# Four-head self-attention with residual projection and ReLU over 2048 sequences

A Trainium2 kernel in raw Bass, and a series of changes to it. Each change is traced through the code, then its result is given.

The kernel works through N = 256 bodies of eight sequences, each body being four tiles of two 64-token sequences, in N + 2 pipelined steps that every engine runs from its own program. The tensor engine transposes x, forms the four projections from F32R high and low parts, and computes scores, transposed probabilities and weighted values in PSUM. The scalar engine copies PSUM into qk, vr and probs_t and applies Exp, the vector engine splits x, takes row maxima, subtracts them and normalizes, and GpSimd adds the residual and applies the ReLU. The sync engine loads x, stores y and copies the opposite partition half of vr into v_rows. vr has four buffers and v_rows, attn and y have two, and explicit semaphores, counted by body or half body once the setup is done, order the handovers.

## The reference

~~~python
import numpy as np
import jax
import jax.numpy as jnp
def _softmax(x, axis=-1):
    return jax.nn.softmax(x, axis=axis)
def _gelu(x):
    return jax.nn.gelu(x, approximate=True)
def _silu(x):
    return jax.nn.silu(x)
def _sigmoid(x):
    return jax.nn.sigmoid(x)
def _layernorm(x, axis=-1, eps=1e-05):
    m = jnp.mean(x, axis=axis, keepdims=True)
    v = jnp.var(x, axis=axis, keepdims=True)
    return (x - m) / jnp.sqrt(v + eps)
def _scatter_add(tgt, idx, src, axis=0):
    return tgt.at[idx].add(src)
def _segment_sum(src, seg, n):
    return jax.ops.segment_sum(src, seg, n)
kernel_name = 'mk_rec_standalone_d1_rec_r8_585824'
def setup_inputs(seed: int=0):
    np.random.seed(seed)
    _w = jnp.asarray
    def _rec_inputs():
        import jax
        import jax.numpy as jnp
        _rk = jax.random.key(seed)
        r_x = -0.000154596 + 0.999967 * jax.random.normal(jax.random.fold_in(_rk, 1), (2048, 64, 128), jnp.float32)
        return r_x
    r_x = _rec_inputs()
    def _L0_rec_setup():
        import jax, jax.numpy as jnp
        import numpy as np
        B, F, E = (2048, 64, 128)
        ATT_D, HEADS = (32, 4)
        def _split_heads(t):
            b, f, _ = t.shape
            return t.reshape(b, f, HEADS, ATT_D).transpose(2, 0, 1, 3)
        key = jax.random.key(seed)
        k0, k1, k2, k3, k4 = jax.random.split(key, 5)
        return {'x': jax.random.normal(k0, (B, F, E), dtype=jnp.float32), 'W_query': jax.random.normal(k1, (E, ATT_D * HEADS), dtype=jnp.float32) * 0.05, 'W_key': jax.random.normal(k2, (E, ATT_D * HEADS), dtype=jnp.float32) * 0.05, 'W_value': jax.random.normal(k3, (E, ATT_D * HEADS), dtype=jnp.float32) * 0.05, 'W_res': jax.random.normal(k4, (E, ATT_D * HEADS), dtype=jnp.float32) * 0.05}
    _L0_rec_all = _L0_rec_setup()
    _L0_rec_in = {k: v for k, v in _L0_rec_all.items() if k in ('W_query', 'W_key', 'W_value', 'W_res')}
    del _L0_rec_all
    return {'r_x': r_x, 'L0_rec_W_query': _L0_rec_in['W_query'], 'L0_rec_W_key': _L0_rec_in['W_key'], 'L0_rec_W_value': _L0_rec_in['W_value'], 'L0_rec_W_res': _L0_rec_in['W_res']}
def reference(r_x, L0_rec_W_query, L0_rec_W_key, L0_rec_W_value, L0_rec_W_res):
    import jax
    import jax.numpy as jnp
    def _L0_rec_ref(x, W_query, W_key, W_value, W_res):
        import jax, jax.numpy as jnp
        import numpy as np
        B, F, E = (2048, 64, 128)
        ATT_D, HEADS = (32, 4)
        def _split_heads(t):
            b, f, _ = t.shape
            return t.reshape(b, f, HEADS, ATT_D).transpose(2, 0, 1, 3)
        q = _split_heads(jnp.einsum('bfe,ed->bfd', x, W_query))
        k = _split_heads(jnp.einsum('bfe,ed->bfd', x, W_key))
        v = _split_heads(jnp.einsum('bfe,ed->bfd', x, W_value))
        scores = jnp.einsum('hbqd,hbkd->hbqk', q, k)
        attn = jax.nn.softmax(scores, axis=-1)
        out = jnp.einsum('hbqk,hbkd->hbqd', attn, v)
        out = out.transpose(1, 2, 0, 3).reshape(x.shape[0], x.shape[1], HEADS * ATT_D)
        out = out + jnp.einsum('bfe,ed->bfd', x, W_res)
        return jax.nn.relu(out)
    y = _L0_rec_ref(r_x, L0_rec_W_query, L0_rec_W_key, L0_rec_W_value, L0_rec_W_res)
    return y
_drawn_inputs = setup_inputs
def setup_inputs(seed=0):
    import zlib
    import numpy as np
    out = dict(_drawn_inputs(seed))
    spreads = {}
    factors = {}
    for name, (base, spread) in spreads.items():
        noise = np.random.default_rng([zlib.crc32(name.encode()), seed]).standard_normal(out[name].shape)
        drawn = base * np.exp(spread * noise) if base else spread * noise
        out[name] = jnp.asarray(drawn.astype(out[name].dtype))
    for name, factor in factors.items():
        out[name] = (out[name] * factor).astype(out[name].dtype)
    return out
~~~

## The kernel

This version passes the check below.

~~~python
from contextlib import ExitStack
import concourse.bass as bass
from concourse import mybir
F32 = mybir.dt.float32
F32R = mybir.dt.float32r
ALU = mybir.AluOpType
ACT = mybir.ActivationFunctionType
AX_X = mybir.AxisListType.X
P = 128
HEADS = 4
D = 32
F = 64
PAIRS = 2
SEQS = 2
TILES = 4
HALF = 2
BANK = 512
TOK = TILES * P
HTOK = HALF * P
VW = D + 1
OW = D + 2
O_AT = TILES * F
RING = 4
def attention_program(nc, x, w_query, w_key, w_value, w_res, out):
    B, _, E = x.shape
    COLS = HEADS * D
    assert E == P and COLS == P and x.shape[1] == F and F * SEQS == P
    N = B // (SEQS * TILES)
    assert N * SEQS * TILES == B and N % RING == 0 and N >= 3 * RING
    x_bodies = x.rearrange("(n u s) f e -> n (s f) u e", u=TILES, s=SEQS)
    out_bodies = out.rearrange("(n u s) f e -> n (s f) u e", u=TILES, s=SEQS)
    with ExitStack() as ctx:
        def sb(name, shape, dt=F32):
            return ctx.enter_context(nc.sbuf_tensor(name, shape, dt))
        def banks(name, n=1):
            return ctx.enter_context(nc.psum_tensor(name, [P, n * BANK], F32))
        def sem(name):
            return ctx.enter_context(nc.semaphore(name))
        ident = sb("ident", [P, P])
        w_raw = sb("w_raw", [P, 4, COLS])
        w_hi = sb("w_hi", [P, 4, COLS], F32R)
        w_lo = sb("w_lo", [P, 4, COLS], F32R)
        x_in = sb("x_in", [P, 2, TILES, E])
        x_hi = [sb(f"x_hi{n}", [P, TOK], F32R) for n in range(RING)]
        x_lo = [sb(f"x_lo{n}", [P, TOK], F32R) for n in range(RING)]
        y = sb("y", [P, 2, TILES, COLS])
        qk = sb("qk", [P, 2, 2, HTOK])
        vr = [sb(f"vr{n}", [P, 2, 4, HALF, PAIRS, VW]) for n in range(RING)]
        v_rows = [sb(f"v_rows{n}", [P, 2, HALF, PAIRS, VW]) for n in range(2)]
        row_max = sb("row_max", [P, HEADS * TILES])
        shifted = sb("shifted", [P, TILES, HEADS, F])
        probs = sb("probs", [P, TILES, HEADS, F])
        probs_t = sb("probs_t", [P, 2, HALF * PAIRS, P])
        inv_sum = sb("inv_sum", [P, HEADS, TILES])
        attn = sb("attn", [P, 2, TILES, HEADS, D])
        ps_so = banks("ps_so", HEADS)
        ps_x, ps_qk, ps_vr, ps_pt = banks("ps_x"), banks("ps_qk"), banks("ps_vr"), banks("ps_pt")
        w_loaded = sem("w_loaded")
        x_loaded = [sem(f"x_loaded{n}") for n in range(2)]
        y_stored = [sem(f"y_stored{n}") for n in range(2)]
        v_moved = [sem(f"v_moved{n}") for n in range(2)]
        ident_zero, ident_ready = sem("ident_zero"), sem("ident_ready")
        ones_ready = sem("ones_ready")
        whi_ready, wlo_ready = sem("whi_ready"), sem("wlo_ready")
        xt_done, xhi_ready, xlo_ready = sem("xt_done"), sem("xhi_ready"), sem("xlo_ready")
        s_done, max_ready, shifted_ready, probs_ready = sem("s_done"), sem("max_ready"), sem("shifted_ready"), sem("probs_ready")
        o_done, inv_ready, attn_ready, y_ready = sem("o_done"), sem("inv_ready"), sem("attn_ready"), sem("y_ready")
        qk_done, qk_ready = sem("qk_done"), sem("qk_ready")
        vr_done, vr_ready = sem("vr_done"), sem("vr_ready")
        pt_done, pt_ready, sum_ready = sem("pt_done"), sem("pt_ready"), sem("sum_ready")
        block = ctx.enter_context(nc.Block())
        def run(step):
            for i in range(N + 2):
                step(i, i % RING)
        def has(i):
            return 0 <= i < N
        def halves(i, a):
            return i * 2 + a + 1
        def dma_count(i, n, each):
            return (i - n % 2) * (8 * each) + 16 * each
        @block.sync
        def _(sp):
            def load(i, n):
                sp.dma_start(x_in[:, n % 2], x_bodies[i]).then_inc(x_loaded[n % 2], 16)
            def step(i, n):
                if has(i + 4):
                    sp.wait_ge(xt_done, i + 3)
                    load(i + 4, n)
                if has(i):
                    sp.wait_ge(vr_ready, halves(i, 1))
                    if has(i - 2):
                        sp.wait_ge(o_done, i - 1)
                    for j in range(2):
                        other = slice((1 - j) * F, (2 - j) * F)
                        sp.dma_start(
                            v_rows[n % 2][j * F:(j + 1) * F].rearrange("k a t p d -> k a (t p d)"),
                            vr[n][other, :, j].rearrange("k a t p d -> k a (t p d)"),
                        ).then_inc(v_moved[n % 2], 16)
                if has(i - 2):
                    sp.wait_ge(y_ready, i - 1)
                    sp.dma_start(out_bodies[i - 2], y[:, n % 2]).then_inc(y_stored[n % 2], 16)
            for i in range(4):
                if i >= 2:
                    sp.wait_ge(xt_done, i - 1)
                load(i, i)
            run(step)
            for n in range(2):
                sp.wait_ge(y_stored[n], 8 * N)
        @block.gpsimd
        def _(pool):
            def step(i, n):
                if has(i - 2):
                    pool.wait_ge(attn_ready, i - 1)
                    if has(i - 4):
                        pool.wait_ge(y_stored[n % 2], dma_count(i - 4, n, 1))
                    for a in range(2):
                        nc.gpsimd.tensor_tensor(
                            y[:, n % 2, a * HALF:(a + 1) * HALF].rearrange("k t (p j d) -> k j (t p) d", j=2, d=D),
                            attn[:, n % 2, a * HALF:(a + 1) * HALF].rearrange("k t (p j) d -> k j (t p) d", j=2),
                            vr[(n + 2) % RING][:, a, 2:4, :, :, 0:D].rearrange("k j t p d -> k j (t p) d"),
                            ALU.add).then_inc(sum_ready, 1)
                    pool.wait_ge(sum_ready, halves(i - 2, 1))
                    nc.gpsimd.tensor_scalar(y[:, n % 2], y[:, n % 2], 0.0, None, ALU.max).then_inc(y_ready, 1)
            nc.gpsimd.memset(ident[:, :], 0.0).then_inc(ident_zero, 1)
            for n in range(RING):
                last = nc.gpsimd.memset(vr[n][:, :, :, :, :, :], 1.0)
            last.then_inc(ones_ready, 1)
            pool.wait_ge(ident_zero, 1)
            nc.gpsimd.affine_select(out=ident[:, :], in_=ident[:, :], compare_op=ALU.not_equal, fill=1.0, base=0,
                                    pattern=[[-1, P]], channel_multiplier=1).then_inc(ident_ready, 1)
            run(step)
        @block.tensor
        def _(pe):
            def transpose_x(i, n):
                pe.wait_ge(x_loaded[n % 2], dma_count(i, n, 1))
                if has(i - 1):
                    pe.wait_ge(xlo_ready, i)
                for u in range(TILES):
                    last = nc.tensor.transpose(ps_x[:, u * P:(u + 1) * P], x_in[:, n % 2, u, :], ident[:, :])
                last.then_inc(xt_done, 1)
            def project_qk(i, n, a):
                pe.wait_ge(xlo_ready, i + 1)
                if a == 1 or has(i - 1):
                    pe.wait_ge(qk_ready, halves(i, a) - 1)
                tok = slice(a * HTOK, (a + 1) * HTOK)
                for w in range(2):
                    ps = ps_qk[:, w * HTOK:(w + 1) * HTOK]
                    nc.tensor.matmul(ps, w_hi[:, w, :], x_hi[n][:, tok], start=True, stop=False)
                    nc.tensor.matmul(ps, w_lo[:, w, :], x_hi[n][:, tok], start=False, stop=False)
                    last = nc.tensor.matmul(ps, w_hi[:, w, :], x_lo[n][:, tok], start=False, stop=True)
                last.then_inc(qk_done, 1)
            def project_vr(i, n, a):
                if a == 1 or has(i - 1):
                    pe.wait_ge(vr_ready, halves(i, a) - 1)
                w_vr_hi = w_hi[:, 2:4, :].rearrange("p w c -> p (w c)")
                w_vr_lo = w_lo[:, 2:4, :].rearrange("p w c -> p (w c)")
                for t in range(HALF):
                    ps = ps_vr[:, t * 2 * COLS:(t + 1) * 2 * COLS]
                    tok = slice((a * HALF + t) * P, (a * HALF + t + 1) * P)
                    nc.tensor.matmul(ps, x_hi[n][:, tok], w_vr_hi, start=True, stop=False)
                    nc.tensor.matmul(ps, x_hi[n][:, tok], w_vr_lo, start=False, stop=False)
                    last = nc.tensor.matmul(ps, x_lo[n][:, tok], w_vr_hi, start=False, stop=True)
                last.then_inc(vr_done, 1)
            def score(i):
                pe.wait_ge(qk_ready, halves(i, 1))
                for u in range(TILES):
                    for s in range(SEQS):
                        for h in range(HEADS):
                            a, b = u // HALF, u % HALF * SEQS + s
                            rows, at = slice(h * D, (h + 1) * D), h * BANK + u * F
                            last = nc.tensor.matmul(
                                ps_so[s * F:(s + 1) * F, at:at + F], qk[rows, a, 0, b * F:(b + 1) * F],
                                qk[rows, a, 1, b * F:(b + 1) * F], start=True, stop=True)
                last.then_inc(s_done, 1)
            def transpose_probs(i, a):
                if a == 1 or has(i - 1):
                    pe.wait_ge(pt_ready, halves(i, a) - 1)
                for t in range(HALF):
                    for p in range(PAIRS):
                        c, pair = t * PAIRS + p, probs[:, a * HALF + t, p * 2:p * 2 + 2, :].rearrange("q j f -> q (j f)")
                        last = nc.tensor.transpose(ps_pt[:, c * P:(c + 1) * P], pair, ident[:, :])
                last.then_inc(pt_done, 1)
            def weigh_values(i, n, a):
                pe.wait_ge(pt_ready, halves(i, a))
                if a == 0:
                    pe.wait_ge(v_moved[n % 2], dma_count(i, n, 2))
                for t in range(HALF):
                    for p in range(PAIRS):
                        for j in range(2):
                            for s in range(SEQS):
                                rows = slice(j * F, (j + 1) * F)
                                at = (p * 2 + j) * BANK + O_AT + (a * HALF + t) * OW
                                v = vr[n][rows, a, j, t, p, :] if s == j else v_rows[n % 2][rows, a, t, p, :]
                                last = nc.tensor.matmul(
                                    ps_so[s * F:(s + 1) * F, at:at + VW],
                                    probs_t[rows, a, t * PAIRS + p, s * F:(s + 1) * F],
                                    v, start=True, stop=True)
                return last
            def step(i, n):
                if 0 < i <= N:
                    pe.wait_ge(shifted_ready, i)
                if has(i - 3):
                    pe.wait_ge(attn_ready, i - 2)
                if has(i - 2):
                    weigh_values(i - 2, (n + 2) % RING, 0)
                    weigh_values(i - 2, (n + 2) % RING, 1).then_inc(o_done, 1)
                if has(i):
                    score(i)
                if has(i - 1):
                    pe.wait_ge(probs_ready, i)
                    transpose_probs(i - 1, 0)
                if has(i + 1):
                    project_qk(i + 1, (n + 1) % RING, 0)
                if has(i):
                    project_vr(i, n, 0)
                if has(i - 1):
                    transpose_probs(i - 1, 1)
                if has(i + 1):
                    project_qk(i + 1, (n + 1) % RING, 1)
                if has(i + 2):
                    transpose_x(i + 2, n)
                if has(i):
                    project_vr(i, n, 1)
            pe.wait_ge(ident_ready, 1)
            transpose_x(0, 0)
            pe.wait_ge(wlo_ready, 1)
            project_qk(0, 0, 0)
            project_qk(0, 0, 1)
            transpose_x(1, 1)
            run(step)
        @block.scalar
        def _(act):
            def copy_qk(i, a):
                act.wait_ge(qk_done, halves(i, a))
                if has(i - 1):
                    act.wait_ge(s_done, i)
                nc.scalar.copy(qk[:, a].rearrange("p w t -> p (w t)"), ps_qk[:, :]).then_inc(qk_ready, 1)
            def copy_vr(i, n, a):
                act.wait_ge(vr_done, halves(i, a))
                if has(i - 4):
                    act.wait_ge(v_moved[n % 2], dma_count(i - 4, n, 2))
                    act.wait_ge(o_done, i - 3)
                    act.wait_ge(sum_ready, halves(i - 4, a))
                nc.scalar.copy(
                    vr[n][:, a, :, :, :, 0:D],
                    ps_vr[:, :].rearrange("k (t j p d) -> k j t p d", t=HALF, j=4, p=PAIRS)).then_inc(vr_ready, 1)
            def copy_pt(i, a):
                act.wait_ge(pt_done, halves(i, a))
                if has(i - 1):
                    act.wait_ge(o_done, i)
                nc.scalar.copy(probs_t[:, a].rearrange("p c q -> p (c q)"), ps_pt[:, :]).then_inc(pt_ready, 1)
            def step(i, n):
                if has(i - 1):
                    copy_pt(i - 1, 0)
                if has(i + 1):
                    copy_qk(i + 1, 0)
                if has(i):
                    copy_vr(i, n, 0)
                if has(i - 1):
                    copy_pt(i - 1, 1)
                if has(i + 1):
                    copy_qk(i + 1, 1)
                if has(i):
                    act.wait_ge(shifted_ready, i + 1)
                    if has(i - 1):
                        act.wait_ge(pt_done, halves(i - 1, 1))
                    nc.scalar.activation(probs[:, :].rearrange("q u h f -> q (u h f)"),
                                         shifted[:, :].rearrange("q u h f -> q (u h f)"),
                                         ACT.Exp).then_inc(probs_ready, 1)
                    copy_vr(i, n, 1)
            for w, weight in enumerate((w_query, w_key)):
                act.dma_start(w_raw[:, w, :], weight).then_inc(w_loaded, 16)
            for w, weight in ((2, w_value), (3, w_res)):
                for j in range(2):
                    act.dma_start(w_raw[:, w, j * F:(j + 1) * F].rearrange("e (p d) -> e p d", p=PAIRS),
                                  weight.rearrange("e (p j d) -> e j p d", p=PAIRS, j=2)[:, j]).then_inc(w_loaded, 16)
            act.wait_ge(w_loaded, 96)
            nc.scalar.copy(w_hi[:, :, :], w_raw[:, :, :]).then_inc(whi_ready, 1)
            act.wait_ge(ones_ready, 1)
            copy_qk(0, 0)
            copy_qk(0, 1)
            run(step)
        @block.vector
        def _(dve):
            def split_x(i, n):
                dve.wait_ge(xt_done, i + 1)
                if has(i - 4):
                    dve.wait_ge(vr_done, halves(i - 4, 1))
                nc.vector.tensor_copy(x_hi[n][:, :], ps_x[:, :]).then_inc(xhi_ready, 1)
                dve.wait_ge(xhi_ready, i + 1)
                nc.vector.tensor_tensor(x_lo[n][:, :], ps_x[:, :], x_hi[n][:, :].bitcast(F32),
                                        ALU.subtract).then_inc(xlo_ready, 1)
            def step(i, n):
                bank = ps_so[:, :].rearrange("q (h c) -> q h c", h=HEADS)
                scores = bank[:, :, 0:O_AT].rearrange("q h (u f) -> q h u f", f=F)
                heads = bank[:, :, O_AT:O_AT + TILES * OW].rearrange("q h (u d) -> q h u d", d=OW)
                if has(i):
                    dve.wait_ge(s_done, i + 1)
                    nc.vector.reduce_max(row_max[:, :].rearrange("q (h u) -> q h u", h=HEADS), scores,
                                         AX_X).then_inc(max_ready, 1)
                    dve.wait_ge(max_ready, i + 1)
                    if has(i - 1):
                        dve.wait_ge(probs_ready, i)
                    nc.vector.tensor_tensor(shifted[:, :].rearrange("q u h f -> q h u f"), scores,
                                            row_max[:, :].rearrange("q (h u) -> q h u", h=HEADS).unsqueeze(3)
                                            .to_broadcast([P, HEADS, TILES, F]),
                                            ALU.subtract).then_inc(shifted_ready, 1)
                if has(i - 2):
                    dve.wait_ge(o_done, i - 1)
                    nc.vector.reciprocal(inv_sum[:, :, :], heads[:, :, :, D]).then_inc(inv_ready, 1)
                    dve.wait_ge(inv_ready, i - 1)
                    if has(i - 4):
                        dve.wait_ge(sum_ready, halves(i - 4, 1))
                    nc.vector.tensor_tensor(
                        attn[:, n % 2].rearrange("q u h d -> q h u d"), heads[:, :, :, 0:D],
                        inv_sum[:, :, :].unsqueeze(3).to_broadcast([P, HEADS, TILES, D]),
                        ALU.mult).then_inc(attn_ready, 1)
                if has(i + 2):
                    split_x(i + 2, (n + 2) % RING)
            dve.wait_ge(whi_ready, 1)
            nc.vector.tensor_tensor(w_lo[:, :, :], w_raw[:, :, :], w_hi[:, :, :].bitcast(F32),
                                    ALU.subtract).then_inc(wlo_ready, 1)
            split_x(0, 0)
            split_x(1, 1)
            run(step)
_INS = ["r_x", "L0_rec_W_query", "L0_rec_W_key", "L0_rec_W_value", "L0_rec_W_res"]
def kernel(**inputs):
    import numpy as _np
    import concourse.bacc as _bacc
    from concourse import mybir as _mybir
    from concourse.bass_utils import run_bass_kernel_spmd as _run
    nc = _bacc.Bacc("TRN2", target_bir_lowering=False, num_devices=1)
    arrays, args = {}, []
    for name in _INS:
        a = _np.ascontiguousarray(inputs[name])
        arrays[f"in_{name}_dram"] = a
        args.append(nc.dram_tensor(f"in_{name}_dram", a.shape, _mybir.dt.from_np(a.dtype), kind="ExternalInput").ap())
    shape = inputs["r_x"].shape
    out = nc.dram_tensor("out_0_dram", shape, _mybir.dt.float32, kind="ExternalOutput").ap()
    attention_program(nc, *args, out)
    r = _run(nc, [arrays], core_ids=[0])
    return r.results[0]["out_0_dram"]
~~~

## The check

Each version is built for the chip and then run in the instruction-level simulator with its race detector on. The run must end, and the outputs must be finite and agree with the reference within bounds. A version can fail by a data race (a PSUM bank conflict among them), a semaphore race, a deadlock, NaN or inf, wrong values, a read of memory that it has not written, or a refusal by the build. The simulator fills memory that was never written with NaN and refuses most reads of bytes that still belong to an earlier tile.

## Change 1, to the kernel above

~~~diff
--- before.py
+++ after.py
@@ -64,6 +64,7 @@
         whi_ready, wlo_ready = sem("whi_ready"), sem("wlo_ready")
         xt_done, xhi_ready, xlo_ready = sem("xt_done"), sem("xhi_ready"), sem("xlo_ready")
         s_done, max_ready, shifted_ready, probs_ready = sem("s_done"), sem("max_ready"), sem("shifted_ready"), sem("probs_ready")
+        v_moved = sem("v_moved")
         o_done, inv_ready, attn_ready, y_ready = sem("o_done"), sem("inv_ready"), sem("attn_ready"), sem("y_ready")
         qk_done, qk_ready = sem("qk_done"), sem("qk_ready")
         vr_done, vr_ready = sem("vr_done"), sem("vr_ready")
@@ -86,16 +87,6 @@
                 if has(i + 4):
                     sp.wait_ge(xt_done, i + 3)
                     load(i + 4, n)
-                if has(i):
-                    sp.wait_ge(vr_ready, halves(i, 1))
-                    if has(i - 2):
-                        sp.wait_ge(o_done, i - 1)
-                    for j in range(2):
-                        other = slice((1 - j) * F, (2 - j) * F)
-                        sp.dma_start(
-                            v_rows[n % 2][j * F:(j + 1) * F].rearrange("k a t p d -> k a (t p d)"),
-                            vr[n][other, :, j].rearrange("k a t p d -> k a (t p d)"),
-                        ).then_inc(v_moved[n % 2], 16)
                 if has(i - 2):
                     sp.wait_ge(y_ready, i - 1)
                     sp.dma_start(out_bodies[i - 2], y[:, n % 2]).then_inc(y_stored[n % 2], 16)
@@ -121,6 +112,16 @@
                             ALU.add).then_inc(sum_ready, 1)
                     pool.wait_ge(sum_ready, halves(i - 2, 1))
                     nc.gpsimd.tensor_scalar(y[:, n % 2], y[:, n % 2], 0.0, None, ALU.max).then_inc(y_ready, 1)
+                if has(i):
+                    pool.wait_ge(vr_ready, halves(i, 1))
+                    if has(i - 2):
+                        pool.wait_ge(o_done, i - 1)
+                    for j in range(2):
+                        other = slice((1 - j) * F, (2 - j) * F)
+                        last = nc.gpsimd.tensor_copy(
+                            v_rows[n % 2][j * F:(j + 1) * F].rearrange("k a t p d -> k a (t p d)"),
+                            vr[n][other, :, j].rearrange("k a t p d -> k a (t p d)"))
+                    last.then_inc(v_moved, 1)
             nc.gpsimd.memset(ident[:, :], 0.0).then_inc(ident_zero, 1)
             for n in range(RING):
                 last = nc.gpsimd.memset(vr[n][:, :, :, :, :, :], 1.0)
@@ -183,7 +184,7 @@
             def weigh_values(i, n, a):
                 pe.wait_ge(pt_ready, halves(i, a))
                 if a == 0:
-                    pe.wait_ge(v_moved[n % 2], dma_count(i, n, 2))
+                    pe.wait_ge(v_moved, i + 1)
                 for t in range(HALF):
                     for p in range(PAIRS):
                         for j in range(2):
@@ -238,7 +239,7 @@
             def copy_vr(i, n, a):
                 act.wait_ge(vr_done, halves(i, a))
                 if has(i - 4):
-                    act.wait_ge(v_moved[n % 2], dma_count(i - 4, n, 2))
+                    act.wait_ge(v_moved, i - 3)
                     act.wait_ge(o_done, i - 3)
                     act.wait_ge(sum_ready, halves(i - 4, a))
                 nc.scalar.copy(
~~~

The copy of the opposite half of vr[n] into v_rows moves from two DMAs on the sync engine to two GpSimd tensor_copy instructions, and a single semaphore v_moved is raised once per body. Two things are to be checked: whether the count that weigh_values and copy_vr await on v_moved covers both copies, and whether the copies' place in the GpSimd step lets every wait on v_moved be met.

Only a body's second copy carries `last.then_inc(v_moved, 1)`. The Trainium skill's GPSIMD Engine Reference has each core finish its share of one instruction before starting the next, and an instruction complete when all eight cores are done. One count per body covers both copies, and `i + 1` and `i - 3` name bodies i and i - 4.

attn_ready for body i - 2 and vr_ready for body i need GpSimd work from step i - 2 or earlier, so every wait is met.

The same page says consecutive Pool instructions are no barrier between cores. Step 1 issues body 1's j = 0 copy, where core 0 writes partitions 0–15 and reads 64–79. Step 2 waits for attn_ready at 1; behind it weigh_values for body 0 awaited v_moved at 1, body 0's count. Body 1's copies are unawaited when the first `nc.gpsimd.tensor_tensor` lets core 4 read partitions 64–79 beside core 0; the race detector counts two cores reading the same partitions at once as a race, whatever the bytes. `nc.gpsimd.tensor_scalar` and body 2's copies collide likewise, later in the queue.

Verdict: it fails with a data race.

Result: the version failed with a data race.

~~~text
RaceCondition: Serialization hazard (Pool instruction with Q7 core 0 reading SBUF partitions 64-79 then Pool instruction with Q7 core 4 reading SBUF partitions 64-79): the earlier instruction is Pool instruction #14 and engine Pool is only synchronized with Pool instructions through #13 when the current instruction issues; two Q7 cores both reading, or both writing, the same 16 SBUF partitions at the same time can corrupt data and hang the Pool engine (seen on trn2 hardware). Make the Pool engine wait for the earlier instruction's completion before it issues the current one.
Earlier instruction:
I-1091 :  PL TensorCopy wait:S[vr_ready]>=4 out=[dt.float32@v_rows1_set:[[264, 64], [1, 264]]] in=[dt.float32@vr1_set+67584:[[1056, 64], [528, 2], [1, 132]]] 
Current instruction:
[cut]
~~~

## Change 2, to the kernel above

~~~diff
--- before.py
+++ after.py
@@ -58,12 +58,12 @@
         w_loaded = sem("w_loaded")
         x_loaded = [sem(f"x_loaded{n}") for n in range(2)]
         y_stored = [sem(f"y_stored{n}") for n in range(2)]
-        v_moved = [sem(f"v_moved{n}") for n in range(2)]
         ident_zero, ident_ready = sem("ident_zero"), sem("ident_ready")
         ones_ready = sem("ones_ready")
         whi_ready, wlo_ready = sem("whi_ready"), sem("wlo_ready")
         xt_done, xhi_ready, xlo_ready = sem("xt_done"), sem("xhi_ready"), sem("xlo_ready")
         s_done, max_ready, shifted_ready, probs_ready = sem("s_done"), sem("max_ready"), sem("shifted_ready"), sem("probs_ready")
+        v_moved = sem("v_moved")
         o_done, inv_ready, attn_ready, y_ready = sem("o_done"), sem("inv_ready"), sem("attn_ready"), sem("y_ready")
         qk_done, qk_ready = sem("qk_done"), sem("qk_ready")
         vr_done, vr_ready = sem("vr_done"), sem("vr_ready")
@@ -86,16 +86,6 @@
                 if has(i + 4):
                     sp.wait_ge(xt_done, i + 3)
                     load(i + 4, n)
-                if has(i):
-                    sp.wait_ge(vr_ready, halves(i, 1))
-                    if has(i - 2):
-                        sp.wait_ge(o_done, i - 1)
-                    for j in range(2):
-                        other = slice((1 - j) * F, (2 - j) * F)
-                        sp.dma_start(
-                            v_rows[n % 2][j * F:(j + 1) * F].rearrange("k a t p d -> k a (t p d)"),
-                            vr[n][other, :, j].rearrange("k a t p d -> k a (t p d)"),
-                        ).then_inc(v_moved[n % 2], 16)
                 if has(i - 2):
                     sp.wait_ge(y_ready, i - 1)
                     sp.dma_start(out_bodies[i - 2], y[:, n % 2]).then_inc(y_stored[n % 2], 16)
@@ -121,6 +111,18 @@
                             ALU.add).then_inc(sum_ready, 1)
                     pool.wait_ge(sum_ready, halves(i - 2, 1))
                     nc.gpsimd.tensor_scalar(y[:, n % 2], y[:, n % 2], 0.0, None, ALU.max).then_inc(y_ready, 1)
+                if has(i):
+                    pool.wait_ge(vr_ready, halves(i, 1))
+                    if has(i - 2):
+                        pool.wait_ge(o_done, i - 1)
+                    if has(i - 2):
+                        pool.wait_ge(y_ready, i - 1)
+                    for j in range(2):
+                        other = slice((1 - j) * F, (2 - j) * F)
+                        nc.gpsimd.tensor_copy(
+                            v_rows[n % 2][j * F:(j + 1) * F].rearrange("k a t p d -> k a (t p d)"),
+                            vr[n][other, :, j].rearrange("k a t p d -> k a (t p d)")).then_inc(v_moved, 1)
+                        pool.wait_ge(v_moved, i * 2 + j + 1)
             nc.gpsimd.memset(ident[:, :], 0.0).then_inc(ident_zero, 1)
             for n in range(RING):
                 last = nc.gpsimd.memset(vr[n][:, :, :, :, :, :], 1.0)
@@ -183,7 +185,7 @@
             def weigh_values(i, n, a):
                 pe.wait_ge(pt_ready, halves(i, a))
                 if a == 0:
-                    pe.wait_ge(v_moved[n % 2], dma_count(i, n, 2))
+                    pe.wait_ge(v_moved, i * 2 + 2)
                 for t in range(HALF):
                     for p in range(PAIRS):
                         for j in range(2):
@@ -238,7 +240,7 @@
             def copy_vr(i, n, a):
                 act.wait_ge(vr_done, halves(i, a))
                 if has(i - 4):
-                    act.wait_ge(v_moved[n % 2], dma_count(i - 4, n, 2))
+                    act.wait_ge(v_moved, i * 2 - 6)
                     act.wait_ge(o_done, i - 3)
                     act.wait_ge(sum_ready, halves(i - 4, a))
                 nc.scalar.copy(
~~~

The half-swap of vr[n] into v_rows moves from sync-engine DMAs to two GpSimd tensor_copy instructions, each raising a single v_moved by one and followed by a wait. Two things are to be checked: whether the GpSimd waits on attn_ready, vr_ready, o_done and y_ready can all be met in step order, and whether the v_moved counts in weigh_values and copy_vr stand for both copies of the intended body.

In step i GpSimd awaits attn_ready at i - 1. That follows o_done from weigh_values for body i - 2, which needs v_moved at 2i - 2, raised in step i - 2. vr_ready at 2i + 2 needs copy_vr for body i, whose v_moved, o_done and sum_ready waits concern body i - 4, added in step i - 2. o_done at i - 1 marks the last read of that v_rows buffer, and y_ready at i - 1 comes from the `tensor_scalar` just issued. The GpSimd work that each of these waits needs is already queued, so each is met.

Each copy adds 1, so bodies 0 to i add 2i + 2, the count in weigh_values. `i * 2 - 6` equals 2(i - 4) + 2, both copies of body i - 4.

The Trainium skill's GPSIMD Engine Reference lets one core start the next instruction while another finishes the last. In step 0 vr_ready comes behind ones_ready and ident_ready, which close the setup work. From step 2 on the y_ready wait closes the maximum before the copies, and `pool.wait_ge(v_moved, i * 2 + j + 1)` closes each copy, so no cross-half read overlaps other Pool work.

Verdict: it passes the check.

Result: the version passed the check.

## Change 3, on top of change 2

~~~diff
--- before.py
+++ after.py
@@ -240,7 +240,7 @@
             def copy_vr(i, n, a):
                 act.wait_ge(vr_done, halves(i, a))
                 if has(i - 4):
-                    act.wait_ge(v_moved, i * 2 - 6)
+                    act.wait_ge(v_moved, i - 3)
                     act.wait_ge(o_done, i - 3)
                     act.wait_ge(sum_ready, halves(i - 4, a))
                 nc.scalar.copy(
~~~

The count that copy_vr awaits on v_moved before it refills vr[n] becomes i - 3 in place of i * 2 - 6. Two things are to be checked: whether both tensor_copy reads of vr[n] for body i - 4 are complete before copy_vr writes it, and whether the waits on o_done and sum_ready order copy_vr behind every other reader of that vr[n].

The copies of body i - 4 bring v_moved to 2i - 6, while the new wait asks for i - 3; for body 8 that is 5 against 10. The next line is `act.wait_ge(o_done, i - 3)`. o_done reaches i - 3 on the last matmul of weigh_values for body i - 4, and that body's first half came behind `pe.wait_ge(v_moved, i * 2 + 2)`, which for body i - 4 is 2i - 6. Both copies were complete before those matmuls were issued, so the o_done wait puts them before the refill.

vr[n] of body i - 4 has two other readers. The matmuls of weigh_values complete in program order, as the Trainium skill's page "TensorE: Matmul & The Clock Gate" states, so o_done on the last covers both halves. The GpSimd add of step i - 2 reads `vr[(n + 2) % RING][:, a, 2:4, :, :, 0:D]` and raises sum_ready to halves(i - 4, a). copy_vr awaits that count and writes only half a, so it follows every reader.

Verdict: it passes the check.

Result: the version passed the check.
